# A change to a kernel

A Trainium2 kernel in raw Bass. Each change is traced through the code before it is run; then its result is given, and at the end why.

## The inputs

From the reference program:

~~~python
kernel_name = 'mk_xattn_ffn_d2_seqx_r4_0da4d4'
~~~

The reference program's inputs, by name, type and shape:

~~~text
x: float32 [16, 112, 256]
ctx_1024: float32 [16, 375, 256]
L0_xattn_Wqkv: float32 [256, 768]
L0_xattn_bqkv: float32 [768]
L0_xattn_Wqkv_aux: float32 [256, 768]
L0_xattn_bqkv_aux: float32 [768]
L0_xattn_Wo: float32 [256, 256]
L0_xattn_bo: float32 [256]
L0_xattn_g: float32 [16]
L0_ffn_W1: float32 [8, 256, 512]
L0_ffn_b1: float32 [8, 512]
L0_ffn_W2: float32 [8, 512, 256]
L0_ffn_b2: float32 [8, 256]
L0_ffn_Wr: float32 [256, 8]
L0_ffn_br: float32 [8]
L1_xattn_Wk: float32 [256, 256]
L1_xattn_Wv: float32 [256, 256]
L1_xattn_bv: float32 [256]
L1_xattn_Wq: float32 [256, 256]
L1_xattn_bq: float32 [256]
L1_xattn_Wo: float32 [256, 256]
L1_xattn_bo: float32 [256]
L1_ffn_Wg: float32 [256, 16]
L1_ffn_w1: float32 [16, 256, 1024]
L1_ffn_w2: float32 [16, 1024, 256]
~~~

## The kernel

This version passes the check below. Parts that the changes do not touch are left out, as marked.

~~~python
import math
from contextlib import ExitStack
import concourse.bass as bass
from concourse import mybir
F32 = mybir.dt.float32
BF16 = mybir.dt.bfloat16
I32 = mybir.dt.int32
ALU = mybir.AluOpType
ACT = mybir.ActivationFunctionType
AX = mybir.AxisListType.X
B, T, D = 16, 112, 256
S = 375
H, DH = 16, 16
KC, NC = 125, 3
CHUNKS = ((0, 128), (128, 128), (256, S - 256))
KV = S + T
# ... lines 17 to 20 left out
QK = NT * DH
ROWS = QK + 6
HG = 4
P = 128
E0, F0 = 8, 512
# ... lines 26 to 29 left out
N = B * T
REGION = N + P
ROW0 = D + 1
ROW1 = 2 * D + 2
K_WORDS = H * KV // 2
STACK = K_WORDS + H * T // 2
FIRST = 6
FEW = 5
# ... lines 38 to 43 stand in the diff
        self.i, self.c, self.n, self.unroll = i, c, n, unroll
        self.parity = c % 2
        self.quarter = c % 4
        self.third = c % 3
# ... lines 48 to 53 left out
    def count(self, per=1, plus=0):
        const = per * self.c + plus
        assert const > (0 if self.looped() else -1)
        return const if isinstance(self.i, int) else self.i * (self.unroll * per) + const
    def looped(self):
        return not isinstance(self.i, int)
    def turn(self, per=16, plus=0, of=2):
        const = per * (self.c // of) + plus
        assert const > (0 if self.looped() else -1)
        return const if isinstance(self.i, int) else self.i * (self.unroll // of * per) + const
    def at(self):
        return bass.ds(self.number(), 1)
    def rows(self, size):
        return bass.ds(self.number(size), size)
    def real(self):
        return self.looped() or 0 <= self.c < self.n
def steps(engine, step, n, first, last, end, unroll=2):
    loops = (last - first + 1) // unroll
    for c in range(first):
        step(Item(0, c, n))
    with engine.Fori(0, loops) as i:
        for c in range(unroll):
            step(Item(i, first + c, n, unroll))
    for c in range(first + loops * unroll, end):
# ... lines 78 to 86 left out
def program(nc, a, out):
    with ExitStack() as ctx:
        g = Shared()
        g.nc = nc
        def sb(name, shape, dt=F32, where=ctx):
            return where.enter_context(nc.sbuf_tensor(name, shape, dt))
# ... lines 93 to 98 left out
        def phase(run, *args):
# ... lines 100 to 110 left out
        g.sb, g.sem, g.dram, g.keep_busy = sb, sem, dram, keep_busy
        g.psum = ctx.enter_context(nc.psum_tensor("psum", [P, 8, 512], F32))
        g.bank = [g.psum[:, k, :] for k in range(8)]
# ... lines 114 to 119 left out
        g.sorted0 = dram("sorted0", (E0 * REGION + P, ROW0))
# ... lines 121 to 135 left out
        g.acc = [sb(f"counts{p}", [T, E0], BF16) for p in range(2)]
# ... lines 137 to 145 left out
        with ExitStack() as layer0:
# ... lines 147 to 152 left out
            phase(attention0, nc, a, g)
            phase(ffn0, nc, a, g)
        g.x_first = [sb(f"e1_x_in{k}", [C1, ROW1]) for k in range(2)]
        phase(attention1, nc, a, out, g)
        phase(ffn1, nc, a, out, g)
# ... lines 158 to 173 left out
def attention0(nc, a, g_):
    sem, dram, psum, bank, xs, ident, ident16 = g_.sem, g_.dram, g_.psum, g_.bank, g_.xs, g_.ident, g_.ident16
    neg_half, eps = g_.neg_half, g_.eps
    with ExitStack() as phase:
        def sb(name, shape, dt=F32):
            return g_.sb(name, shape, dt, phase)
        taken = 0
        def early(shape, dt=F32):
            nonlocal taken
            words = math.prod(shape[1:]) // (1 if dt == F32 else 2)
            view = g_.rings[0:shape[0], taken:taken + words]
            taken += words
            assert taken <= 8 * RING
            if dt != F32:
                view = view.bitcast(dt)
            names = "abcd"[:len(shape) - 1]
            return view.rearrange(f"p ({' '.join(names)}) -> p {' '.join(names)}", **dict(zip(names, shape[1:])))
        w_x = early([P, 2, 3 * D])
# ... lines 192 to 203 stand in the diff
        ln_mv = sb("ln_mv", [T, 2])
        ln_rstd = sb("ln_rstd", [T, 2])
        xn = [sb(f"xn{p}", [T, D]) for p in range(2)]
        xt = [sb(f"xt{p}", [P, 2, T]) for p in range(2)]
        ct = [early([P, 2, S]) for p in range(2)]
        k_parts = [early([P, 3, 2, KV], BF16) for p in range(2)]
        q_parts = [sb(f"q_parts{p}", [P, 3, 2, T], BF16) for p in range(2)]
        k_rest = early([P, 2, KV])
        q_rest = sb("q_rest", [P, 2, T])
        k_stack = [g_.stacks[0:ROWS, p, 0:K_WORDS].bitcast(BF16).rearrange("r (h n) -> r h n", h=H) for p in range(3)]
        q_stack = [g_.stacks[0:ROWS, p, K_WORDS:STACK].bitcast(BF16).rearrange("r (h n) -> r h n", h=H) for p in range(3)]
        k_flat = [k_stack[p].rearrange("r h n -> r (h n)") for p in range(3)]
        q_flat = [q_stack[p].rearrange("r h t -> r (h t)") for p in range(3)]
        v = [early([P, NC + 1, H, 2 * DH]) for p in range(2)]
        neg_max = sb("neg_max", [T, 2, H])
# ... lines 219 to 225 stand in the diff
        mixed_rows = sb("mixed_rows", [T, 2, P])
        mixed = sb("mixed", [P, 2, T])
        sides = normed[0:ROWS, :, :, :].rearrange("t g s d -> t (g s d)").bitcast(BF16)[:, 0:KV]
# ... lines 229 to 234 stand in the diff
            return w_p[0:1, k // 6, k // 2 % 3, k % 2, 0:n]
        sizes = dict(tile_no=TILES, edges=ROW_TILES, regions=E0, one_row=E0, taken=E0, tiles_of=E0, tiles_to=E0,
                     owner=TILES, start=TILES, local=TILES, inside=TILES, offset=TILES)
        table = {name: slot(k, n) for k, (name, n) in enumerate(sizes.items())}
# ... lines 239 to 242 left out
        def pad(engine, experts):
            engine.wait_ge(s["nexts_ready"], 1)
            empty = g_.empty[0:PAD // 2, :].rearrange("p (o n) -> p o n", o=1).broadcast_to((PAD // 2, 2, ROW0))
            for e in experts:
                at = engine.value_load(nexts_i[0:1, e:e + 1], min_val=0, max_val=E0 * REGION - PAD)
                places = g_.sorted0[bass.ds(at, PAD), :].rearrange("(o p) n -> p o n", o=2)
                engine.dma_start(places, empty).then_inc(s["padded"], 16)
        s = {n: sem(n) for n in """consts w_loaded w_made bias_made bias_mm bias_ready x0_loaded x1_loaded x2_loaded x3_loaded x5_loaded bias_loaded out_loaded sides_made sides_ready
            g_limit g_exp gate_step inv_gate_ready bv_mix bv_mm bv_t c_mm c_ready
            ln_stats_ready ln_mv_ready ln_eps_ready ln_rstd_ready xn_ready xc_ready
            xt_mm ct_mm xt_ready ct_ready v01_mm v23_mm v_ready qk_mm ka0_mm ka1_mm
            high_done rest_done mid_done low_done scored max_done msplit mt_mm mt_ready
            logits_mm exp_done pv_done pv_out turned_mm inverted scaled mixed_made mixed_mm mixed_ready wo_mm x1_ready
# ... lines 256 to 260 left out
        s_mr = [sem(f"max_ready{p}") for p in range(2)]
        block = phase.enter_context(nc.Block())
        @block.sync
        def _(sp):
            def load_context(n):
                rows = a["ctx_1024"][n.at()]
                whole = rows[:, 0:2 * P, :].rearrange("o (c k) d -> k (o c) d", k=P)
                sp.dma_start(ctx_in[n.parity][:, 0:2, :], whole).then_inc(s_ctx[n.parity], 16)
                sp.dma_start(ctx_in[n.parity][0:CHUNKS[2][1], 2, :], rows[:, 2 * P:S, :].rearrange("o k d -> k (o d)")).then_inc(s_ctx[n.parity], 16)
            sp.dma_start(xs[:, 0, :], a["x"][0]).then_inc(s["x0_loaded"], 16)
            sp.dma_start(bias_rows[0:2, :], a["L0_xattn_bqkv"][0:2 * D].rearrange("(r n) -> r n", r=2)).then_inc(s["bias_loaded"], 16)
            sp.dma_start(bias_rows[2:3, :], a["L0_xattn_bqkv_aux"][D:2 * D].rearrange("(r n) -> r n", r=1)).then_inc(s["bias_loaded"], 16)
# ... lines 273 to 275 left out
            def load_rows(first, end, done):
                sp.dma_start(xs[:, first:end, :], a["x"][first:end].rearrange("b t d -> t b d")).then_inc(s[done], 16)
# ... lines 278 to 280 left out
            def copy_terms(b, part):
                for t in range(NT):
                    rows = slice(DH * t, DH * t + DH)
                    if TERMS_K[t] == part:
                        sp.dma_start(k_stack[b.third][rows, :, :], k_parts[b.parity][:, part, :, :]).then_inc(s_stack[b.third], 16)
                    if TERMS_Q[t] == part:
                        sp.dma_start(q_stack[b.third][rows, :, :], q_parts[b.parity][:, part, :, :]).then_inc(s_stack[b.third], 16)
            def step(b):
# ... lines 289 to 295 left out
                if b.real():
                    if (b - 3).real():
                        sp.wait_ge(s["logits_mm"], (b - 3).count(16, 16))
                    sp.wait_ge(s["high_done"], b.count(6, 6))
# ... lines 300 to 312 left out
                if b.c == FIRST + E0:
                    sp.wait_ge(r.own["emptied"], 2)
                    sp.dma_start(g_.sorted0[E0 * REGION:E0 * REGION + P, :], g_.empty[:, :]).then_inc(g_.s_zero, 16)
            def load_down(first, end):
                for e in range(first, end):
                    sp.dma_start(g_.w2[:, e, :, :], a["L0_ffn_W2"][e].rearrange("(k p) d -> p k d", p=P)).then_inc(g_.s_w2, 16)
            def load_later(b):
                if b.c == B + 1:
                    sp.wait_ge(s["logits_mm"], 16 * (B - 2))
                    sp.wait_ge(s_mr[(B - 2) % 2], 16 * (1 + (B - 2) // 2))
                    load_down(0, E0 // 2)
                if b.c == B + 2:
                    sp.wait_ge(s["logits_mm"], 16 * (B - 1))
                    sp.wait_ge(s_mr[(B - 1) % 2], 16 * (1 + (B - 1) // 2))
# ... lines 327 to 349 left out
        def _(pool):
# ... lines 351 to 379 left out
            def step(b):
# ... lines 381 to 384 left out
                if (b - 2).real():
                    if not b.looped() and b.c == 2:
                        pool.wait_ge(s["c_ready"], 1)
# ... lines 388 to 396 left out
                if b.c == B + 2:
                    for name, step_, count in (("tile_no", 1, TILES), ("edges", P, ROW_TILES), ("regions", REGION, E0)):
# ... lines 399 to 403 left out
                if (b - 4).real():
                    r.scatter(pool, b - 4, r.rows, g_.sorted0, E0 * REGION)
# ... lines 406 to 408 left out
        def _(act):
# ... lines 410 to 412 left out
            act.dma_start(g_wide[:, :], g_row.broadcast_to((P, H))).then_inc(s["out_loaded"], 16)
# ... lines 414 to 419 left out
            def load_rest():
# ... lines 421 to 423 left out
                for p in range(3):
                    wide = sides[QK:ROWS, :].rearrange("k (o n) -> k o n", o=1).broadcast_to((ROWS - QK, H, KV))
                    act.dma_start(k_stack[p][QK:ROWS, :, :], wide).then_inc(s["sides_ready"], 16)
# ... lines 427 to 441 left out
            def high_k(b, h):
                nc.scalar.activation(k_parts[b.parity][:, 0, h, 0:S], bank[(0, 3)[h]][:, 0:S], ACT.Identity,
                                     bias=bias_t[:, h, 2:3]).then_inc(s["high_done"], 1)
            def step(b):
                if (b - 3).real():
                    n = b - 3
# ... lines 448 to 456 stand in the diff
                            act.wait_ge(s["turned_mm"], (n - 1).count(2, u + 1))
                        nc.scalar.copy(pv[u][:, :, :, :].rearrange("p g s t -> p (g s t)"), bank[6 + u][:, 0:4 * T]).then_inc(s["pv_out"], 1)
                if b.real():
# ... lines 460 to 464 left out
                    if (b - 2).real():
                        act.wait_ge(s_spill[b.parity], (b - 2).turn(16, 16))
# ... lines 467 to 472 left out
                if (b - 2).real():
                    n = b - 2
                    act.wait_ge(s["mt_mm"], n.count(1, 1))
                    if (b - 3).real():
                        act.wait_ge(s_mr[(b - 3).parity], (b - 3).turn(16, 16))
                    nc.scalar.copy(mt[:, :], bank[3][0:QK, 256:256 + T // 2].bitcast(BF16)).then_inc(s["mt_ready"], 1)
                    act.wait_ge(s["mt_ready"], n.count(1, 1))
                    act.dma_start(q_stack[n.third][QK:ROWS, :, :], mt[:, :]).then_inc(s_mr[n.parity], 16)
                if (b - 1).real():
                    n = b - 1
                    act.wait_ge(s["v01_mm"], n.count(1, 1))
                    nc.scalar.copy(v[n.parity][:, 0:2, :, 0:DH],
                                   bank[0][:, :].rearrange("p (c h d) -> p c h d", c=2, h=H)).then_inc(s["v_ready"], 1)
                    act.wait_ge(s["v23_mm"], n.count(1, 1))
                    last_rows = CHUNKS[2][1]
                    nc.scalar.copy(v[n.parity][0:last_rows, 2, :, 0:DH],
                                   bank[1][0:last_rows, 0:D].rearrange("p (h d) -> p h d", h=H)).then_inc(s["v_ready"], 1)
                    nc.scalar.copy(v[n.parity][0:T, 3, :, 0:DH],
                                   bank[1][0:T, D:2 * D].rearrange("p (h d) -> p h d", h=H)).then_inc(s["v_ready"], 1)
# ... lines 492 to 496 left out
                if b.real():
                    if (b - 2).real():
                        act.wait_ge(s_stack[(b - 2).third], (b - 2).turn(192, 192, 3))
                    if not b.looped() and b.c == 0:
# ... lines 501 to 504 left out
                    for h in range(2):
                        for o, high in enumerate((k_parts[b.parity][:, 0, h, S:KV], q_parts[b.parity][:, 0, h, :])):
                            nc.scalar.activation(high, bank[2][:, (2 * h + o) * T:(2 * h + o + 1) * T],
                                                 ACT.Identity, bias=bias_t[:, h, 1 - o:2 - o]).then_inc(s["high_done"], 1)
                    act.wait_ge(s["ka0_mm"], b.count(1, 1))
                    high_k(b, 0)
                    if not b.looped() and b.c == 1:
                        load_rest()
                        act.wait_ge(s["g_limit"], 1)
                        for o, sign in enumerate((1.0, -1.0)):
                            nc.scalar.activation(inv_gate[:, o, :], g_wide[:, :], ACT.Exp, scale=sign).then_inc(s["g_exp"], 1)
# ... lines 516 to 519 left out
        def _(dve):
# ... lines 521 to 534 left out
            def heads_inside():
                dve.wait_ge(s["bias_loaded"], 32)
                nc.vector.tensor_copy(bias_turned[:, :, :].rearrange("r a (d h) -> r a d h", d=DH),
                                      bias_rows[:, :].rearrange("r (h a d) -> r a d h", a=2, d=DH)).then_inc(s["bias_made"], 1)
                dve.wait_ge(s["w_loaded"], 32)
                for c in range(2):
                    for o, raw in enumerate((w_x[:, c, 0:D], w_x[:, c, D:2 * D], w_aux[:, c, 0:D])):
                        nc.vector.tensor_copy(w_p[:, c, o, :, :].rearrange("p a (d h) -> p a d h", d=DH),
                                              raw.rearrange("p (h a d) -> p a d h", a=2, d=DH)).then_inc(s["w_made"], 1)
# ... lines 544 to 546 left out
            def gates():
                dve.wait_ge(s["out_loaded"], 16 * 5)
                nc.vector.tensor_scalar(g_wide[:, :], g_wide[:, :], -80.0, 80.0, ALU.max, ALU.min).then_inc(s["g_limit"], 1)
                dve.wait_ge(s["g_exp"], 2)
                nc.vector.tensor_scalar(inv_gate[:, :, :], inv_gate[:, :, :], 1.0, None, ALU.add).then_inc(s["inv_gate_ready"], 1)
                dve.wait_ge(s["inv_gate_ready"], 1)
                nc.vector.reciprocal(gate[:, :, :], inv_gate[:, :, :]).then_inc(s["gate_step"], 1)
                dve.wait_ge(s["gate_step"], 1)
                for o in range(2):
                    row = bv[o].rearrange("t (h d) -> t h d", h=H)
                    wide = gate[0:T, o, :].rearrange("t (h o) -> t h o", o=1).broadcast_to((T, H, DH))
# ... lines 558 to 560 left out
                for p in range(2):
                    for c in range(NC + 1):
                        o = 0 if c == NC else 1
                        nc.vector.tensor_copy(v[p][:, c, :, DH:2 * DH], inv_gate[:, o, :].rearrange("k (h o) -> k h o", o=1).broadcast_to((P, H, DH))).then_inc(s["inv_gate_ready"], 1)
            def normalise(n, u):
# ... lines 566 to 569 left out
                turned = bank[6 + u][0:T, :].rearrange("t (k d) -> t k d", k=H)
                nc.vector.reciprocal(inv_sum[u][:, :].rearrange("t (k o) -> t k o", o=1), turned[:, :, DH:DH + 1]).then_inc(s["inverted"], 1)
                dve.wait_ge(s["inverted"], n.count(2, u + 1))
                nc.vector.tensor_tensor(normed[:, :, :, :].rearrange("t g s (j d) -> t (g s j) d", d=DH), turned[:, :, 0:DH],
                                        inv_sum[u][:, :].rearrange("t (k o) -> t k o", o=1).broadcast_to((T, H, DH)), ALU.mult).then_inc(s["scaled"], 1)
# ... lines 575 to 577 left out
            def lay_out():
                step, vec = s["table_step"], nc.vector
                def wide(name, rows, to):
                    pattern = "t (o e) -> t o e" if rows else "t (j o) -> t j o"
# ... lines 582 to 606 left out
                vec.scalar_tensor_tensor(out=table["offset"], in0=table["owner"], scalar=float(REGION), in1=table["local"],
# ... lines 608 to 615 left out
                dve.wait_ge(s["b1_made"], 1)
                dve.wait_ge(s["row_made"], 1)
            def rest_k(b, h):
                nc.vector.scalar_tensor_tensor(out=k_rest[:, h, 0:S], in0=bank[(0, 3)[h]][:, 0:S], scalar=bias_t[:, h, 2:3],
                                               in1=k_parts[b.parity][:, 0, h, 0:S], op0=ALU.add, op1=ALU.subtract).then_inc(s["rest_done"], 1)
            def rest_qk(b):
                for h in range(2):
                    for o, (rest, high) in enumerate(((k_rest[:, h, S:KV], k_parts[b.parity][:, 0, h, S:KV]), (q_rest[:, h, :], q_parts[b.parity][:, 0, h, :]))):
                        nc.vector.scalar_tensor_tensor(out=rest, in0=bank[2][:, (2 * h + o) * T:(2 * h + o + 1) * T],
                                                       scalar=bias_t[:, h, 1 - o:2 - o], in1=high,
                                                       op0=ALU.add, op1=ALU.subtract).then_inc(s["rest_done"], 1)
            def step(b):
                for k in range(8):
                    if (b - 2).real():
                        n = b - 2
                        dve.wait_ge(s["scored"], n.count(8, k + 1))
                        if k == 0 and (n - 1).real():
                            dve.wait_ge(s["msplit"], n.count(4))
                        pair, h = 2 - 2 * (k % 2), 2 * k
                        nc.vector.tensor_reduce(neg_max[:, 0, h:h + 2], psum[0:T, pair:pair + 2, 0:S], AX, ALU.max, negate=True)
                        nc.vector.tensor_reduce(neg_max[:, 1, h:h + 2], psum[0:T, pair:pair + 2, S:KV], AX, ALU.max, negate=True).then_inc(s["max_done"], 1)
# ... lines 637 to 658 left out
                if (b - 4).real():
                    r.choose(dve, b - 4, r.bias[:, :])
                if b.real():
                    if (b - 1).real():
# ... lines 663 to 674 stand in the diff
                    n = b - 3
                    dve.wait_ge(s["wo_mm"], n.count(1, 1))
                    dve.wait_ge(s["xc_ready"], n.count(1, 1))
                    row = xs[:, n.at(), :].rearrange("t o d -> t (o d)")
# ... lines 679 to 687 left out
                if b.c == 2:
                    dve.wait_ge(s["c_mm"], 1)
                    nc.vector.tensor_tensor(c_wide[:, :], bank[5][0:T, 0:D], c_wide[:, :], ALU.add).then_inc(s["c_ready"], 1)
            unrolled_steps(dve, step)
        @block.tensor
        def _(pe):
            pe.wait_ge(s["consts"], 6)
            pe.wait_ge(s["bias_made"], 1)
            for h in range(2):
                last = nc.tensor.transpose(bank[7][:, 3 * h:3 * h + 3], bias_turned[:, h, :], ident[0:3, 0:3])
# ... lines 698 to 707 left out
            def turn(n, u):
                pe.wait_ge(s["pv_out"], n.count(2, u + 1))
                for g in range(2):
                    for o in range(2):
                        k = 2 * g + o
                        last = nc.tensor.transpose(bank[6 + u][0:T, k * P:(k + 1) * P], pv[u][:, g, o, :], ident[:, :])
                last.then_inc(s["turned_mm"], 1)
# ... lines 715 to 717 left out
            def max_scores(n, k):
                if k == 0:
                    pe.wait_ge(s_stack[n.third], n.turn(192, 192, 3))
                    if (n + 1).real():
                        pe.wait_ge(s["rest_done"], n.count(6, 11))
                if k == 1:
                    if (n + 1).real():
                        pe.wait_ge(s["rest_done"], n.count(6, 12))
                    pe.wait_ge(s["v_ready"], n.count(3, 3))
                    if (n - 2).real():
                        pe.wait_ge(s["x1_ready"], (n - 2).count(1, 1))
                if k >= 2:
                    pe.wait_ge(s["max_done"], n.count(8, k - 1))
                for j in range(2):
                    h = 2 * k + j
                    rows = min(P, (H - h) * T)
                    last = nc.tensor.matmul(bank[2 - 2 * (k % 2) + j][0:rows, 0:KV], q_flat[n.third][0:QK, h * T:h * T + rows],
                                            k_stack[n.third][0:QK, h, :], start=True, stop=True)
                last.then_inc(s["scored"], 1)
            def logits(n, k):
                g, c = k // 4, k % 4
                if k < 2 and (n - 2).real():
                    pe.wait_ge(*(r.logits_read(n - 2) if k == 0 else r.counts_read(n - 2)))
                if k >= 2:
                    pe.wait_ge(s["exp_done"], n.count(16, k - 1))
                lo, keys = (S, T) if c == 0 else CHUNKS[c - 1]
                for j in range(4):
                    h = 4 * g + j
                    first = h * KV + lo
                    wide = min(P, H * KV - first)
                    last = nc.tensor.matmul(bank[4 + k % 2][0:wide, j * T:(j + 1) * T], k_flat[n.third][:, first:first + wide],
                                            q_stack[n.third][:, h, :], start=True, stop=True)
                last.then_inc(s["logits_mm"], 1)
            def values(n, k):
                g, c = k // 4, k % 4
                pe.wait_ge(s["exp_done"], n.count(16, k + 1))
                if k in (0, 8) and (n - 1).real():
                    pe.wait_ge(s["mixed_ready"], (n - 1).count(2, k // 8 + 1))
                keys, chunk, o = (T, 3, 0) if c == 0 else (CHUNKS[c - 1][1], c - 1, 1)
                for j in range(4):
# ... lines 758 to 764 stand in the diff
                if n.c == B - 1:
                    pe.wait_ge(s["nexts_ready"], 1)
                at = (n.c - (B - 2)) * E0
                nc.tensor.matmul(bank[7][0:1, at:at + E0], r.ones[:, 0:1], g_.acc[1 - n.parity][:, :], start=True, stop=True).then_inc(s["totals"], 1)
# ... lines 769 to 799 left out
            def turn_context(b, h):
                for c, (lo, keys) in enumerate(CHUNKS):
                    last = nc.tensor.transpose(bank[1 + h][:, lo:lo + keys], ctx_in[b.parity][0:keys, c, h * P:(h + 1) * P],
                                               ident[0:keys, 0:keys])
                return last
            def keys_of(b, h):
                for a_ in range(2):
# ... lines 807 to 832 stand in the diff
                    if (b - 2).real():
                        pe.wait_ge(s["max_done"], (b - 2).count(8, 7))
                    elif (b - 1).real():
                        pe.wait_ge(s["rest_done"], 6)
# ... lines 837 to 847 stand in the diff
                        pe.wait_ge(s["max_done"], (b - 2).count(8, 8))
                    elif (b - 1).real():
                        pe.wait_ge(s["rest_done"], 6)
# ... lines 851 to 860 left out
                if (b - 3).real():
                    turn(b - 3, 0)
                    turn(b - 3, 1)
# ... lines 864 to 893 left out
                if b.real():
# ... lines 895 to 898 left out
                    if not b.looped() and b.c == 0:
                        pe.wait_ge(s["w_made"], 6)
                        pe.wait_ge(s["bias_ready"], 1)
                    keys_of(b, 1)
                    for h in range(2):
                        for o in range(2):
# ... lines 905 to 917 stand in the diff
                        pe.wait_ge(s["v_ready"], (b - 1).count(3, 3))
                    pe.wait_ge(s["mixed_ready"], n.count(2, 2))
                    for h in range(2):
# ... lines 921 to 936 left out
def batch_routing(nc, g, phase, experts, region, tag, scores, scored, counts, acc, expd=None, deep=2):
    def sb(name, shape, dt=F32):
        return g.sb(f"{tag}_{name}", shape, dt, phase)
# ... lines 940 to 942 left out
    r.before = sb("before", [T, T], BF16)
    r.ones = sb("ones", [T, T], BF16)
    r.logits = sb("logits", [T, experts])
    r.best = sb("best", [T, 1])
    r.cand = sb("cand", [T, experts])
    r.first = sb("first", [T, 1])
# ... lines 949 to 960 left out
    def constants(pool):
# ... lines 962 to 970 left out
        nc.gpsimd.memset(acc[0][:, :], 0.0).then_inc(s["made"], 1)
        pool.wait_ge(s["made"], 6)
    def choose_negated(dve, n):
        if not n.looped() and n.c == 0:
            dve.wait_ge(s["made"], 6)
        dve.wait_ge(scored, n.count(1, 1))
        if (n - 1).real():
            dve.wait_ge(expd, (n - 1).count(1, 1))
        nc.vector.tensor_reduce(r.best[:, :], scores(n), AX, ALU.min).then_inc(s["steps"], 1)
        dve.wait_ge(s["steps"], n.count(3, 1))
        nc.vector.scalar_tensor_tensor(out=r.cand[:, :], in0=scores(n), scalar=r.best[:, :], in1=r.down[:, :],
                                       op0=ALU.is_le, op1=ALU.mult).then_inc(s["steps"], 1)
        dve.wait_ge(s["steps"], n.count(3, 2))
        nc.vector.tensor_reduce(r.first[:, :], r.cand[:, :], AX, ALU.max).then_inc(s["steps"], 1)
        dve.wait_ge(s["steps"], n.count(3, 3))
        nc.vector.tensor_scalar(r.onehot[:, :], r.down[:, :], r.first[:, :], None, ALU.is_equal).then_inc(s["chosen"], 1)
        nc.vector.tensor_scalar(r.start[:, :], r.first[:, :], -float(region), float(experts * region), ALU.mult, ALU.add).then_inc(s["started"], 1)
    def choose(dve, n, bias):
        if not n.looped() and n.c == 0:
            dve.wait_ge(s["made"], 6)
        dve.wait_ge(scored, n.count(1, 1))
        nc.vector.tensor_tensor(r.logits[:, :], scores(n), bias, ALU.add).then_inc(s["steps"], 1)
        dve.wait_ge(s["steps"], n.count(CHOICE, 1))
        nc.vector.tensor_reduce(r.best[:, :], r.logits[:, :], AX, ALU.max).then_inc(s["steps"], 1)
        dve.wait_ge(s["steps"], n.count(CHOICE, 2))
        nc.vector.scalar_tensor_tensor(out=r.cand[:, :], in0=r.logits[:, :], scalar=r.best[:, :], in1=r.down[:, :],
                                       op0=ALU.is_ge, op1=ALU.mult).then_inc(s["steps"], 1)
        dve.wait_ge(s["steps"], n.count(CHOICE, 3))
        nc.vector.tensor_reduce(r.first[:, :], r.cand[:, :], AX, ALU.max).then_inc(s["steps"], 1)
        dve.wait_ge(s["steps"], n.count(CHOICE, 4))
        nc.vector.tensor_scalar(r.onehot[:, :], r.down[:, :], r.first[:, :], None, ALU.is_equal).then_inc(s["chosen"], 1)
        nc.vector.tensor_scalar(r.start[:, :], r.first[:, :], -float(region), float(experts * region), ALU.mult, ALU.add).then_inc(s["started"], 1)
    def count(pe, n):
        pe.wait_ge(s["chosen"], n.count(1, 1))
        if (n - 1).real():
            pe.wait_ge(s["placing"], (n - 1).count(PLACING, 2))
        nc.tensor.matmul(counts, r.before[:, :], r.onehot[:, :], start=True, stop=False)
        nc.tensor.matmul(counts, r.ones[:, :], acc[n.parity][:, :], start=False, stop=True).then_inc(s["counted"], 1)
    def place_rows(dve, n, limit=None):
        dve.wait_ge(s["counted"], n.count(1, 1))
        nc.vector.tensor_tensor(acc[1 - n.parity][:, :], acc[n.parity][:, :], r.onehot[:, :], ALU.add).then_inc(s["placing"], 1)
# ... lines 1012 to 1024 left out
    def scatter(pool, n, rows, to, places):
        pool.wait_ge(s["placed"], n.count(1, 1))
        pool.sem_inc(s["pool_turns"], 1)
        pool.indirect_dma_start(out=to, out_offset=bass.IndirectOffsetOnAxis(r.place_i[place(n)][:, 0:1], 0),
                                in_=rows[place(n)][:, :], in_offset=None, bounds_check=places - 1,
# ... lines 1030 to 1033 left out
    r.constants, r.choose, r.count, r.place_rows, r.place_done = constants, choose, count, place_rows, place_done
    r.choose_negated, r.place_in_limit, r.chosen_step = choose_negated, place_in_limit, lambda n: (s["steps"], n.count(3, 2))
    r.scatter, r.scattered_all = scatter, scattered_all
    r.logits_read = lambda n: (s["steps"], n.count(CHOICE, 1))
    r.counts_read = lambda n: (s["placing"], n.count(PLACING, 2))
    return r
def router0(nc, g, phase, turn_bank, count_bank):
    def sb(name, shape, dt=F32):
        return g.sb(f"r0_{name}", shape, dt, phase)
    s = {n: g.sem(f"r0_{n}") for n in "loaded emptied stats mv eps rstd normed turned xt scored dve_turns".split()}
    scores = turn_bank[0:T, 2 * T:2 * T + E0]
    r = batch_routing(nc, g, phase, E0, REGION, "r0", lambda n: scores, s["scored"], count_bank[0:T, 0:E0], g.acc)
    r.w = sb("w", [P, 2, E0])
    r.bias = sb("bias", [T, E0])
    r.stat = sb("stat", [T, 6])
    r.mv = sb("mv", [T, 2])
    r.deviation = sb("deviation", [T, 2])
    r.rows = [sb(f"rows{p}", [T, ROW0]) for p in range(2)]
    r.xt = sb("xt", [P, 2, T])
    r.own = s
    acc, width = g.acc, ROW0
# ... lines 1055 to 1070 left out
    def norm(dve, n, xs):
        dve.wait_ge(s["rstd"], n.count(1, 1))
        if (n - 2).real():
            dve.wait_ge(r.scattered[n.parity], (n - 2).turn(16, 16))
            dve.wait_ge(s["turned"], (n - 2).count(1, 1))
        nc.vector.tensor_scalar(r.rows[n.parity][:, 0:D], xs[:, n.at(), :].rearrange("t o d -> t (o d)"), r.mv[:, 0:1], r.deviation[:, 1:2],
                                ALU.subtract, ALU.mult).then_inc(s["normed"], 1)
        nc.vector.tensor_copy(r.rows[n.parity][:, width - 1:width], r.number[:, n.at()])
    def turn(pe, n, ident):
        pe.wait_ge(s["normed"], n.count(1, 1))
        for h in range(2):
            last = nc.tensor.transpose(turn_bank[:, h * T:(h + 1) * T], r.rows[n.parity][:, h * P:(h + 1) * P], ident[0:T, 0:T])
        last.then_inc(s["turned"], 1)
    def copy_in(act, n):
        act.wait_ge(s["turned"], n.count(1, 1))
        if (n - 1).real():
            act.wait_ge(s["scored"], (n - 1).count(1, 1))
        nc.scalar.copy(r.xt[:, :, :], turn_bank[:, 0:2 * T].rearrange("p (k t) -> p k t", k=2)).then_inc(s["xt"], 1)
    def score(pe, n):
        if not n.looped() and n.c == 0:
            pe.wait_ge(s["loaded"], 32)
        pe.wait_ge(s["xt"], n.count(1, 1))
        for h in range(2):
            last = nc.tensor.matmul(scores, r.xt[:, h, :], r.w[:, h, :], start=(h == 0), stop=(h == 1))
        last.then_inc(s["scored"], 1)
    r.empty_rows, r.stats, r.rstd, r.norm, r.turn, r.copy_in, r.score = empty_rows, stats, rstd, norm, turn, copy_in, score
    return r
def ffn0(nc, a, g):
    bank = g.bank
    K2 = F0 // P
    with ExitStack() as phase:
# ... lines 1102 to 1105 left out
        with ExitStack() as tiles:
# ... lines 1107 to 1120 left out
            with block:
                @block.sync
                def _(sp):
                    def load(j):
                        at = sp.value_load(offset_i[0:1, j.at()], min_val=0, max_val=E0 * REGION)
# ... lines 1126 to 1150 left out
                def _(pool):
                    def step(j):
                        if j.real():
                            pool.wait_ge(s_in[j.quarter], j.turn(16, 16, 4))
                            pool.sem_inc(s["pool_turns"], 1)
                            if (j - 4).real():
                                pool.wait_ge(s_out[j.parity], (j - 4).turn(16, 16))
# ... lines 1158 to 1193 left out
                def _(dve):
# ... lines 1195 to 1200 left out
                    def step(j):
                        if (j + 1).real():
                            take_weights(j + 1)
                        if not j.looped() and j.c == 1:
                            dve.wait_ge(g.s_b2, 16)
                        if (j - 1).real():
# ... lines 1207 to 1209 left out
                            if (n - 2).real():
                                dve.wait_ge(s_out[n.parity], (n - 2).turn(16, 16))
# ... lines 1212 to 1215 left out
                def _(pe):
                    def transpose_in(j):
                        pe.wait_ge(s_in[j.quarter], j.turn(16, 16, 4))
# ... lines 1219 to 1252 left out
def attention1(nc, a, out, g):
    bank, xs, ident = g.bank, g.xs, g.ident
    with ExitStack() as phase:
        def sb(name, shape, dt=F32):
            return g.sb("a1_" + name, shape, dt, phase)
        def pair(name, shape, dt=F32):
# ... lines 1259 to 1262 left out
        xn2, xn3 = pair("xn2", [T, D]), pair("xn3", [T, D])
        xt2, xt3 = pair("xt2", [P, 2, T]), pair("xt3", [P, 2, T])
# ... lines 1265 to 1267 left out
        q = pair("q", [P, 2, T])
        ct = pair("ct", [P, 2, S])
        cin = pair("ctx", [KC, NC, D])
        w_qk, w_vo, u, row, wg = g.w_qk, g.w_vo, g.u, g.row, g.wg
        neg_max, total, inverse = pair("neg_max", [T, 1]), pair("total", [T, 1]), pair("inverse", [T, 1])
        prob = pair("prob", [T, S])
        prob_t = pair("prob_t", [KC, NC, T])
        mix = pair("mix", [P, 2, T])
        s = {n: g.sem("a1_" + n) for n in """x2 stats2 mv2 eps2 rstd2 xn2 xc t2 xt2 q_mm q scored maxed
            prob tp prob_t mix_mm mix out_mm inverse x3 stats3 mv3 eps3 rstd3 xn3 x3_stored rows negated expd t3 xt3 logits_mm dve_turns sp_turns""".split()}
        s_ct, s_cin, s_made = psem("ct_loaded"), psem("ctx_loaded"), g.s_made
        acc = pair("acc", [T, E1], BF16)
        rows = [sb(f"rows{k}", [T, ROW1]) for k in range(4)]
        minus_wg = sb("minus_wg", [P, 2, E1])
        expd, sums = sb("expd", [T, E1]), sb("sums", [T, 1])
        r = batch_routing(nc, g, phase, E1, C1, "r1", lambda n: bank[7][0:T, n.rows(E1)], s["logits_mm"], bank[6][0:T, 2 * T:2 * T + E1], acc, s["expd"], 4)
        block = nc.Block()
        with block:
            @block.sync
            def _(sp):
                def load_cin(b):
                    src = a["ctx_1024"][b.at()].rearrange("o (c k) d -> k (o c) d", k=KC)
                    sp.dma_start(cin[b.parity][:, :, :], src).then_inc(s_cin[b.parity], 16)
                def load_made(b):
# ... lines 1292 to 1294 left out
                    sp.dma_start(made[b.parity][:, :], g.made0[b.rows(T), :]).then_inc(s_made[b.parity], 16)
                def load_ct(b):
                    sp.dma_start(ct[b.parity][:, :, :], g.ct_dram[b.at()].rearrange("o p k n -> p (o k) n")).then_inc(s_ct[b.parity], 16)
                def step(b):
                    if (b + 1).real():
                        load_made(b + 1)
                    if b.real():
                        if (b - 2).real():
                            sp.wait_ge(s["scored"], (b - 2).count(1, 1))
# ... lines 1304 to 1327 left out
            def _(pool):
                def ahead(b):
# ... lines 1330 to 1334 left out
                ahead(Item(0, 0, B))
                def step(b):
                    if (b + 1).real():
                        ahead(b + 1)
                    if (b - 2).real():
                        rstd_of(pool, b - 2, 3, mv3, rstd3)
                    if (b - 4).real():
                        r.scatter(pool, b - 4, rows, g.sorted1, E1 * C1)
# ... lines 1343 to 1345 left out
            def _(act):
                def step(b):
# ... lines 1348 to 1352 left out
                    if (b - 1).real():
# ... lines 1354 to 1358 left out
                        nc.scalar.activation(prob[n.parity][:, :], bank[0][0:T, 0:S], ACT.Exp, bias=neg_max[n.parity][:, :],
# ... lines 1360 to 1366 left out
                    if b.real():
                        act.wait_ge(s["q_mm"], b.count(1, 1))
                        if (b - 2).real():
                            act.wait_ge(s["scored"], (b - 2).count(1, 1))
                        if not b.looped() and b.c == 0:
                            nc.scalar.mul(minus_wg[:, :, :], wg[:, :, :], -1.0).then_inc(s["negated"], 1)
                        for h in range(2):
                            nc.scalar.activation(q[b.parity][:, h, :], bank[6][:, h * T:(h + 1) * T], ACT.Identity,
                                                 bias=u[:, h:h + 1], scale=D ** -0.5).then_inc(s["q"], 1)
# ... lines 1376 to 1387 left out
                    if (b - 4).real():
                        act.wait_ge(*r.chosen_step(b - 4))
                        nc.scalar.activation(expd[:, :], bank[7][0:T, (b - 4).rows(E1)], ACT.Exp, bias=r.best[:, :], scale=-1.0,
                                             accum_out=sums[:, :]).then_inc(s["expd"], 1)
                    if (b - 3).real():
                        n = b - 3
                        act.wait_ge(s["xn3"], n.count(1, 1))
                        if (n - 4).real():
                            act.wait_ge(r.scattered[n.quarter], (n - 4).turn(16, 16, 4))
                        nc.scalar.copy(rows[n.quarter][:, 0:D], xn3[n.parity][:, :])
                        nc.scalar.copy(rows[n.quarter][:, D:2 * D], xs[:, n.at(), :].rearrange("t o d -> t (o d)")).then_inc(s["rows"], 1)
                attention_steps(act, step)
            @block.vector
            def _(dve):
# ... lines 1402 to 1415 left out
                def add_made(b):
                    stream = xs[:, b.at(), :].rearrange("t o d -> t (o d)")
                    dve.wait_ge(s_made[b.parity], b.turn(16, 16))
# ... lines 1419 to 1424 left out
                def step(b):
                    if (b - 1).real():
                        n = b - 1
                        dve.wait_ge(s["scored"], n.count(1, 1))
# ... lines 1429 to 1453 left out
                    if (b - 4).real():
# ... lines 1455 to 1457 left out
                        dve.wait_ge(s["rows"], n.count(1, 1))
                        nc.vector.reciprocal(rows[n.quarter][:, 2 * D:2 * D + 1], sums[:, :])
# ... lines 1460 to 1465 left out
            def _(pe):
                def step(b):
# ... lines 1468 to 1476 left out
                    if (b - 1).real():
                        n = b - 1
                        pe.wait_ge(s_ct[n.parity], n.turn(16, 16))
# ... lines 1480 to 1484 left out
                        last.then_inc(s["scored"], 1)
                    if (b - 2).real():
                        n = b - 2
                        pe.wait_ge(s_cin[n.parity], n.turn(16, 16))
# ... lines 1489 to 1496 left out
                    if b.real():
# ... lines 1498 to 1500 left out
                        if (b - 5).real():
                            pe.wait_ge(*r.counts_read(b - 5))
# ... lines 1503 to 1550 left out
def load_w(nc, sp, a, g, e, which):
    k = e.quarter
    if which == 1:
        src = a["L1_ffn_w1"][e.at()].rearrange("o (k p) f -> p (o k) f", p=P)
        sp.dma_start(g.ring1[k][:, :, :], src).then_inc(g.s_ring1[k], 16)
    else:
        src = a["L1_ffn_w2"][e.at()].rearrange("o (k p) d -> p (o k) d", p=P)
        sp.dma_start(g.ring2[k][:, :, :], src).then_inc(g.s_ring2[k], 16)
def ffn1(nc, a, out, g):
    bank = g.bank
# ... lines 1561 to 1565 left out
    with ExitStack() as experts:
# ... lines 1567 to 1572 left out
        with block:
            @block.sync
            def _(sp):
                def load(e):
# ... lines 1577 to 1581 left out
                    sp.dma_start(x_in[e.quarter][:, :], g.sorted1[e.rows(C1), :]).then_inc(s_in[e.parity], 16)
# ... lines 1583 to 1597 left out
            def _(pool):
                def step(e):
                    if e.real():
                        pool.wait_ge(s_in[e.parity], e.turn(16, 16))
                        pool.sem_inc(s["pool_turns"], 1)
                        if (e - 4).real():
                            pool.wait_ge(s_out[e.parity], (e - 4).turn(16, 16))
# ... lines 1605 to 1634 left out
            def _(dve):
                def step(e):
                    if (e - 2).real():
                        n = e - 2
                        dve.wait_ge(s["down"], n.count(1, 1))
                        if (n - 2).real():
                            dve.wait_ge(s_out[n.parity], (n - 2).turn(16, 16))
                        rows = x_in[n.quarter]
                        nc.vector.scalar_tensor_tensor(out=y[n.parity][:, :], in0=bank[6 + n.parity][0:C1, 0:D], scalar=rows[:, 2 * D:2 * D + 1],
                                                       in1=rows[:, D:2 * D], op0=ALU.mult, op1=ALU.add).then_inc(s["down_copy"], 1)
# ... lines 1645 to 1653 left out
            def _(pe):
                def transpose_in(e):
                    pe.wait_ge(s_in[e.parity], e.turn(16, 16))
# ... lines 1657 to 1663 left out
                def step(e):
                    if e.real():
                        pe.wait_ge(s["x_copy"], e.count(1, 1))
                        pe.wait_ge(g.s_ring1[e.quarter], e.turn(16, 16, 4))
# ... lines 1668 to 1678 left out
                    if (e - 1).real():
                        n = e - 1
                        pe.wait_ge(g.s_ring2[n.quarter], n.turn(16, 16, 4))
# ... lines 1682 to 1690 left out
def kernel(**inputs):
# ... lines 1692 to 1696 left out
    for name, value in inputs.items():
        array = np.ascontiguousarray(value)
        arrays[f"in_{name}"] = array
        args[name] = nc.dram_tensor(f"in_{name}", array.shape, mybir.dt.from_np(array.dtype), kind="ExternalInput").ap()
# ... lines 1701 to 1703 left out
~~~

## The check

Each version is built for the chip and then run in the instruction-level simulator with its race detector on. The run must end, and the outputs must be finite and agree with the reference within bounds. A version can fail by a data race, a semaphore race, a deadlock, NaN or inf, wrong values, a read of memory that it has not written, or a refusal by the build. The simulator fills memory that was never written with NaN and refuses most reads of bytes that still belong to an earlier tile. The race detector takes semaphore waits and drains, with what follows from them, as order. Queue order serves between TensorE's matmuls and transposes, except in the row-tile case below; on another engine it does not order a compute instruction's write after an earlier compute instruction's read, whatever the distance. It also counts as data races, when nothing orders them, two engines on one PSUM bank and 32-partition quadrant, reads included; two matmuls from different row tiles of one tiling mode into one bank and quadrant; and two Pool instructions in which different Q7 cores both read or both write the same 16 partitions, the cores being counted from each operand's start partition. A wait on an engine's compute instruction covers its earlier compute instructions. Most reads of SBUF or PSUM bytes last written under another tensor's name are refused, padding included.

## Change 1, to the kernel above

~~~diff
--- before.py
+++ after.py
@@ -38,6 +38,7 @@
 RING = 2 * F1
 assert RING == F1 // P * D
 CLEAR_FROM = 4
+PROBS = 8
 assert (B - 1 - FIRST) // 2 * 2 == E0
 class Item:
     def __init__(self, i, c, n, unroll=2):
@@ -192,12 +193,10 @@
         w_aux = early([P, 2, 2 * D])
         wo = sb("wo", [P, 2, D])
         w_p = early([P, 2, 3, 2, P])
-        bias_rows = sb("bias_rows", [3, D])
-        bias_turned = sb("bias_turned", [3, 2, P])
         bias_t = sb("bias_t", [P, 2, 3])
-        g_wide = sb("g_wide", [P, H])
-        inv_gate = sb("inv_gate", [P, 2, H])
-        gate = sb("gate", [P, 2, H])
+        g_wide = early([P, H])
+        inv_gate = early([P, 2, H])
+        gate = early([P, 2, H])
         c_wide = sb("c_wide", [T, D])
         ctx_in = [early([P, NC, D]) for p in range(2)]
         ln_stats = sb("ln_stats", [T, 6])
@@ -219,7 +218,7 @@
         max_rest = sb("max_rest", [T, 2, H])
         max_parts = sb("max_parts", [T, 2, 3, H], BF16)
         mt = sb("mt", [QK, T], BF16)
-        probs = [sb(f"probs{k}", [P, 4, T]) for k in range(4)]
+        probs = [sb(f"probs{k}", [P, 4, T]) for k in range(PROBS - 2)] + [early([P, 4, T]) for k in range(2)]
         pv = [sb(f"pv{u}", [P, 2, 2, T]) for u in range(2)]
         inv_sum = [sb(f"inv_sum{u}", [T, H]) for u in range(2)]
         normed = sb("normed", [T, 2, 2, P // 2])
@@ -229,6 +228,8 @@
         bv = [probs[o][0:T, :, :].rearrange("t j q -> t (j q)")[:, 0:D] for o in range(2)]
         bv_mix, bv_t = mixed_rows[:, :, :].rearrange("t u d -> t (u d)"), mixed
         r = router0(nc, g_, phase, bank[4], bank[5])
+        bias_rows = r.rows[0][0:3, 0:D]
+        bias_turned = r.rows[1][0:3, 0:D].rearrange("r (a n) -> r a n", a=2)
         nexts_i = sb("nexts_i", [1, E0], I32)
         wo_t, bv_wide = w_x[:, :, 0:D], w_aux[:, :, 0:T]
         def slot(k, n):
@@ -448,9 +449,9 @@
                     for k in range(16):
                         keys = T if k % 4 == 0 else CHUNKS[k % 4 - 1][1]
                         act.wait_ge(s["logits_mm"], n.count(16, k + 1))
-                        act.wait_ge(s["pv_done"], n.count(16, max(k - 3, 0)))
+                        act.wait_ge(s["pv_done"], n.count(16, max(k + 1 - PROBS, 0)))
                         src = bank[4 + k % 2][0:keys, 0:4 * T].rearrange("p (j q) -> p j q", j=4)
-                        nc.scalar.activation(probs[k % 4][0:keys, :, :], src, ACT.Exp, scale=DH ** -0.5).then_inc(s["exp_done"], 1)
+                        nc.scalar.activation(probs[k % PROBS][0:keys, :, :], src, ACT.Exp, scale=DH ** -0.5).then_inc(s["exp_done"], 1)
                     for u in range(2):
                         act.wait_ge(s["pv_done"], n.count(16, 8 * (u + 1)))
                         if (n - 1).real():
@@ -663,12 +664,12 @@
                         dve.wait_ge(s["low_done"], b.count(2))
                     dve.wait_ge(s["high_done"], b.count(6, 1))
                     rest_k(b, 1)
-                    dve.wait_ge(s["high_done"], b.count(6, 5))
-                    rest_qk(b)
                 if (b - 4).real():
                     r.place_rows(dve, b - 4)
                     r.place_done(b - 4)
                 if b.real():
+                    dve.wait_ge(s["high_done"], b.count(6, 5))
+                    rest_qk(b)
                     dve.wait_ge(s["high_done"], b.count(6, 6))
                     rest_k(b, 0)
                 if (b - 3).real():
@@ -758,7 +759,7 @@
                     h = 4 * g + j
                     col = (2 * (g % 2) + o) * T
                     last = nc.tensor.matmul(bank[6 + g // 2][32 * j:32 * j + 32, col:col + T], v[n.parity][0:keys, chunk, h, :],
-                                            probs[k % 4][0:keys, j, :], start=(c <= 1), stop=(c == 0 or c == 3))
+                                            probs[k % PROBS][0:keys, j, :], start=(c <= 1), stop=(c == 0 or c == 3))
                 last.then_inc(s["pv_done"], 1)
             def total(n):
                 pe.wait_ge(r.s["placing"], n.count(3, 1))
@@ -807,26 +808,40 @@
                     last = nc.tensor.matmul(bank[(0, 3)[h]][:, 0:S], w_p[:, a_, 2, h, :], ct[b.parity][:, a_, :],
                                             start=(a_ == 0), stop=(a_ == 1))
                 last.then_inc(s[f"ka{h}_mm"], 1)
+            def first_logits(n):
+                if n.c == 0:
+                    pe.wait_ge(s["c_ready"], 1)
+                    pe.wait_ge(s["sides_ready"], 48)
+                pe.wait_ge(s_mr[n.parity], n.turn(16, 16))
+                logits(n, 0)
+                logits(n, 1)
+            def slots(b):
+                n, ahead = b - 3, b - 2
+                for quad in range(4):
+                    if quad == 0 and n.real() and not (b - 1).real():
+                        first_logits(n)
+                    if ahead.real():
+                        max_scores(ahead, 2 * quad)
+                    if n.real():
+                        if quad > 0:
+                            logits(n, 4 * quad + 1)
+                        else:
+                            logits(n, 2)
+                    if ahead.real():
+                        max_scores(ahead, 2 * quad + 1)
+                    if n.real():
+                        if quad > 0:
+                            logits(n, 4 * quad + 2)
+                        logits(n, 4 * quad + 3)
+                        if quad < 3:
+                            logits(n, 4 * quad + 4)
+                        if quad == 0 and n.c == 0:
+                            pe.wait_ge(s["inv_gate_ready"], 9)
+                        first = max(4 * quad - 4, 0)
+                        for k in range(first, {0: 0, 1: 4, 2: 8, 3: 16}[quad]):
+                            values(n, k)
             def step(b):
-                if (b - 3).real():
-                    n = b - 3
-                    if not b.looped() and b.c == 3:
-                        pe.wait_ge(s["c_ready"], 1)
-                        pe.wait_ge(s["sides_ready"], 48)
-                        pe.wait_ge(s["inv_gate_ready"], 9)
-                    pe.wait_ge(s_mr[n.parity], n.turn(16, 16))
-                for pair in range(8):
-                    if (b - 3).real():
-                        logits(b - 3, 2 * pair)
-                        logits(b - 3, 2 * pair + 1)
-                    if (b - 2).real():
-                        max_scores(b - 2, pair)
-                    if (b - 3).real():
-                        if pair >= 1:
-                            values(b - 3, 2 * pair - 2)
-                            values(b - 3, 2 * pair - 1)
-                if (b - 3).real():
-                    values(b - 3, 14)
+                slots(b)
                 if b.c == 2:
                     constant_row()
                 if b.real():
@@ -837,11 +852,7 @@
                     pe.wait_ge(s_ctx[b.parity], b.turn(32, 32))
                     turn_context(b, 1)
                 if (b - 4).real():
-                    if (b - 3).real():
-                        pe.wait_ge(s["exp_done"], (b - 3).count(16, 15))
                     r.turn(pe, b - 4, ident)
-                if (b - 3).real():
-                    values(b - 3, 15)
                 if b.real():
                     pe.wait_ge(s["xn_ready"], b.count(1, 1))
                     if (b - 2).real():
@@ -905,13 +916,15 @@
                             for a_ in range(2):
                                 last = nc.tensor.matmul(bank[2][:, (2 * h + o) * T:(2 * h + o + 1) * T], w_p[:, a_, 1 - o, h, :],
                                                         xt[b.parity][:, a_, :], start=(a_ == 0), stop=(a_ == 1))
+                        if h == 0 and (b - 4).real():
+                            r.count(pe, b - 4)
                     last.then_inc(s["qk_mm"], 1)
-                if (b - 4).real() and b.real():
-                    r.count(pe, b - 4)
                 if b.real():
                     if (b - 1).real():
                         pe.wait_ge(s["v_ready"], (b - 1).count(3, 1))
                     keys_of(b, 0)
+                if b.real() and (b - 2).real():
+                    first_logits(b - 2)
                 if (b - 3).real():
                     n = b - 3
                     if (b - 1).real():
~~~

### Trace

1. Hunks in order.
 - `PROBS = 8`.
 - `bias_rows` and `bias_turned` lose their tensors and become views of `r.rows[0]` and `r.rows[1]`; `g_wide`, `inv_gate`, `gate` move into `g_.rings` through `early`.
 - `probs` grows from four slots to eight, the last two in `rings`.
 - ACT's `pv_done` wait and slot index use `PROBS`.
 - DVE runs `place_rows` and `place_done` before `rest_qk`.
 - PE: `values` reads `k % PROBS`; `first_logits` and `slots` replace the pair loop; the `exp_done` 15 wait and trailing `values` 14 and 15 go; `r.count` moves between the two halves of the q/k matmuls; `first_logits(b - 2)` follows `keys_of(b, 0)`.

2. Does `early` overflow 8*RING words? The list sums to w_x 1536, w_aux 1024, w_p 1536, gates 16+32+32 = 80, ctx_in 1536, ct 1500, k_parts 2922, k_rest 974, v 4096, probs 896: 16100 words. The earlier list needed 15124, and RING = 2*F1 with F1 a multiple of 128, so 8*RING is at least 15124 rounded up to a multiple of 2048, that is 16384. 16100 fits.

3. SBUF outside the rings: 1024+1024+64+128+128 = 2368 bytes per partition go and two slots of 1792 come, a net growth of 1216 bytes. The total cannot be formed, since many allocations are left out. All new views keep fp32 and partition 0.

4. Are the bias views safe? The two DMAs write `bias_rows` and DVE waits `bias_loaded` 32. DVE writes `bias_turned`, and PE waits `bias_made`. Both are read under the names that wrote them. The later writer is `norm`, which waits `rstd`; that follows router statistics of x1, after many DVE and PE stages. Item 1's write of `rows[1]` comes after DVE has waited `high_done`, whose ACT producer waited for PE matmuls issued after the transposes. Both write-after-reads are ordered by waits.

5. Probability slots. Exp k waits pv_done 16n + max(k-7, 0). For k=8 that is 16n+1, so `values` 0 has released slot 0. For k=15 it is 16n+8, so `values` 7 has released slot 7. For k<8 the wait is 16n, meaning every value matmul of the previous item. Slots 0 and 1 also hold `bv` at the start: exp(0,0) needs logits(0,0), which PE issues after `c_ready`, so that use has ended.

6. Run `slots` in the middle, with logits 0 and 1 already issued. Quad 0: max 0, logits 2, max 1, logits 3 and 4, no values. Quad 1: max 2, logits 5, max 3, logits 6, 7, 8, values 0 to 3. Quad 2: max 4, logits 9, max 5, logits 10, 11, 12, values 4 to 7. Quad 3: max 6, logits 13, max 7, logits 14, 15, values 8 to 15. Each index occurs once and in order.

7. Can ACT and PE block each other there? logits 12 needs exp 10, which needs pv_done 3: values 0 to 3 were issued. logits 13 needs exp 11, pv_done 4: issued. logits 15 needs exp 13, pv_done 6: issued in quad 2. values 15 needs exp 15, pv_done 8: issued. No cycle.

8. The first and last items. Item 0: `first_logits(0)` runs at the end of PE step 2. It waits `c_ready`; `constant_row` was issued earlier in that step, and DVE's step 2 needs only `high_done` 6, fed by ka0_mm issued just before. sides_ready 48 comes from ACT step 1. For the tail, step B has item B-3 started at step B-1; steps B+1 and B+2 take `not (b - 1).real()` and start B-2 and B-1. None is started twice or omitted.

9. Does `s_mr` of item b-2 arrive? ACT sends it after `mt_mm`. PE's own `keys_of(b, 0)` waits v_ready of b-1, which ACT signals after the mt copy; hence `mt_mm` must precede `first_logits` on PE. The stack rows were waited for by `max_scores(b - 2, 0)` in the same step.

10. Banks 4 and 5 at `first_logits(b - 2)`. Its n-2 is b-4. logits 0 waits `logits_read(b - 4)`, so the scores are read, and the xt copy precedes the scores. logits 1 waits `counts_read(b - 4)`. For items 0 and 1 these waits are skipped: item 0 has `c_ready` covering DVE's read of bank 5; item 1 follows values(0,15), which waited exp_done 16, so both banks are read.

11. Is the removed exp_done 15 wait missed by `r.turn` in bank 4 or `r.count` in bank 5? values 15 now comes before both and waits exp_done 16. It is stronger.

12. The DVE and PE reorder. `r.count` needs chosen(b-4); DVE issues `choose` before `rest_k(b, 1)`. `place_rows` then waits `counted`, before `rest_qk`. PE issues the count without needing any rest of item b. ACT's high_k(b, 1), for which DVE waits before placing, has keys_of(b, 1) issued before the count. `last` still names the h=1 matmul, so `qk_mm` covers all four outputs. The rest_done order remains 1, then 4, then 1, so the thresholds 11 and 12 still mean banks 2/3 and bank 0 are read.

13. Value banks. values 0 needs mixed_ready of item b-4, which PE waited for before wo in step b-1. inv_gate_ready 9 equals 1 plus eight copies and is awaited before values(0,0). Accumulation order within banks 6 and 7 is unchanged; the Trainium skill's PSUM page makes `first_mm` clear bits per bank and quadrant, so that order is what matters.

14. Stack reuse: SP waits logits_mm (b-3).count(16,16) before overwriting. Two early logits of the next item come after the sixteen of the current, so the count still means the same item. Late ring users inside this phase may also lie in left-out lines.

15. Forecast: no fault found. The riskiest access is the early logits 1 of item b-2 in bank 5, closed by `counts_read(n - 2)` with `place_rows` moved ahead of `rest_qk`. The unformed SBUF total and the left-out lines leave some doubt; a pass is expected.

Verdict before the run: it passes the check (chance of passing: 82 in 100).

### Result

The version passed the check.

## Why change 1 passed

A near version failed with a data race:

~~~text
PsumBankConflict: PSUM bank conflict (core 0): DVE READ(psum) and the earlier Activation READ(psum) both use PSUM bank 2, partitions 0-31, and nothing orders them: the earlier instruction is Activation instruction #15 and engine DVE is only synchronized with Activation instructions through #13.
Prior Instruction I-993 : ACT Activation out=[dt.bfloat16@q_parts0_set+112:[[672, 128], [1, 112]]] in=[dt.float32@psum_set+1360:[[4096, 128], [1, 112]], dt.float32@bias_t_set+3:[[6, 128], [1, 1]], 1, 0] func=ActivationFunctionType.Identity  update:S[high_done]++1
[cut]
~~~

From that version to this one (the hunks that bear on the fault; 4 others are left out):

~~~diff
--- before.py
+++ after.py
@@ -622,5 +622,4 @@
             def rest_qk(b):
                 for h in range(2):
-                    dve.wait_ge(s["high_done"], b.count(6, 3 + 2 * h))
                     for o, (rest, high) in enumerate(((k_rest[:, h, S:KV], k_parts[b.parity][:, 0, h, S:KV]), (q_rest[:, h, :], q_parts[b.parity][:, 0, h, :]))):
                         nc.vector.scalar_tensor_tensor(out=rest, in0=bank[2][:, (2 * h + o) * T:(2 * h + o + 1) * T],
@@ -666,9 +665,10 @@
                     dve.wait_ge(s["high_done"], b.count(6, 1))
                     rest_k(b, 1)
-                    rest_qk(b)
                 if (b - 4).real():
                     r.place_rows(dve, b - 4)
                     r.place_done(b - 4)
                 if b.real():
+                    dve.wait_ge(s["high_done"], b.count(6, 5))
+                    rest_qk(b)
                     dve.wait_ge(s["high_done"], b.count(6, 6))
                     rest_k(b, 0)
~~~

The near version broke at PSUM bank 2. Each item, ACT reads the four query and key results there for the `high` copies, and DVE reads them again in `rest_qk`.

ACT's six `high_done` increments are `high_k(b, 1)`, four bank 2 reads, then `high_k(b, 0)`. The fifth ends ACT's last bank 2 read. This version has `dve.wait_ge(s["high_done"], b.count(6, 5))` immediately before `rest_qk(b)`, and change 1's diff moves both after `place_rows` and `place_done`.

The near version instead waited inside the loop, `b.count(6, 3 + 2 * h)`: 3 for h = 0. That covers the two reads DVE's data needed, while ACT's h = 1 reads of the same bank were still open. The message fits exactly: the input at `psum_set+1360` is bank 2 (1024) plus 336 = 3 × 112, the h = 1 query, and ACT is instruction #15 while DVE is synchronized through #13, two fewer. The DVE instruction is cut off; likely it is an h = 0 read in `rest_qk`.

The deciding rule, from the message and the Trainium skill's PSUM page, is that two engines may not use one bank and quadrant at once, reads included, whatever the columns.

From item 2 on, early logits in banks 4 and 5 are held by `logits_read` and `counts_read`.

On a chip. No chip run of this version is shown, and a pass in the simulator leaves that open.

The trace in hindsight. The forecast was right. Steps 7 and 10 carried the reordered PE work: their counts (logits 12 after exp 10, pv_done 3; values 15 after pv_done 8) recompute, and the pass settles those doubts in the simulator. But no step asked whether ACT and DVE share bank 2 during `rest_qk`; step 12 checked the `rest_done` order, the count's dependencies and what `qk_mm` covers. The `high_done` 5 wait that closes this went unquoted.

Step 8 is false in "DVE's step 2 needs only `high_done` 6": that step also waits `scored` up to 8 for item 0 and `high_done` 1 and 5. `slots` at step 2 issues those scores first, so its conclusion stands. Step 3's SBUF total rested on left-out lines; the pass settles it.

To carry over. When a wait for another engine's PSUM reads is moved or split, check that its count covers that engine's last access to the whole bank and quadrant, not only the results needed as data.
